# A change to a kernel

A Trainium2 kernel in raw Bass. Each change is traced through the code before it is run; then its result is given, and at the end why.

## The inputs

From the reference program:

~~~python
kernel_name = 'mk_gnn_resnorm_d2_gnn_r8_460da1'
~~~

The reference program's inputs, by name, type and shape:

~~~text
x: float32 [12500, 64]
src: int32 [400000]
dst: int32 [400000]
edge_attr_3: float32 [400000, 3]
L0_gnn_g: float32 [64, 192]
L0_gnn_mu: float32 [3, 3]
L0_gnn_sigma: float32 [3, 3]
L0_gnn_root_w: float32 [64, 64]
L0_gnn_bias: float32 [64]
L1_gnn_W_self1: float32 [64, 64]
L1_gnn_W_neigh1: float32 [64, 64]
L1_gnn_b1: float32 [64]
L1_gnn_W_self2: float32 [64, 64]
L1_gnn_W_neigh2: float32 [64, 64]
L1_gnn_b2: float32 [64]
~~~

## The kernel

This version passes the check below. Parts that the changes do not touch are left out, as marked.

~~~python
from contextlib import ExitStack
import concourse.bass as bass
from concourse import mybir
F32 = mybir.dt.float32
I32 = mybir.dt.int32
F16 = mybir.dt.float16
BF16 = mybir.dt.bfloat16
ALU = mybir.AluOpType
ACT = mybir.ActivationFunctionType
AX_X = mybir.AxisListType.X
P = 128
D = 64
K = 3
A = 3
LN_EPS = 1e-5
SIGMA_EPS = 1e-14
NT = 98
KB = 32
W = 4
JW = P // W
NU = JW // 2
RU = 4
U = 4
CB = KB // U
HB = NT // 2
HP = NT + 1
GW = NT * W
CW = HP * W
NW = NT * JW
AW = K * D + 1
TW = 3 * D
PK = 4096
DT = 2
T4 = 16
TM = 48
NI = (T4 - DT - 1) // 2
QC = DT + 1 + 6 * NI + 3
QM = QC + TM - T4
ORDER = list(range(DT + 1)) \
# ... lines 40 to 43 left out
LP = AT2 + 8
RE = 13896
ROWS = (1, 2, 1, 0)
RB = sum(ROWS)
T_WIN, T_B0, T_CHUNK, T_TILES, T_XT = 0, 11, 12, 12 + U, 12 + U + U // 2
PO = 256
T_X = T_XT + 1
TW_ = T_X + 2 * JW + 2
LW = JW // 2
BIG = float(1 << 23)
PIECES = 14
PARTS = ((0, 26), (26, 24), (50, 24), (74, 24))
def gnn_kernel(nc, x, src, dst, attr, g, mu, sigma, root_w, bias, w_self1, w_neigh1, b1,
               w_self2, w_neigh2, b2, out):
    N = x.shape[0]
    E = src.shape[0]
    NB = NT * KB
    GE = KB * P
    FULL = E // GE
    REST = E - FULL * GE
    LAST = N - (NT - 1) * P
    EVEN = FULL // 16 * 16
    PAD = NT * P - 1
    assert FULL == NT - 1 and 0 < REST < GE and REST % P == 0 and 0 < LAST < P and PAD >= N
    count = [nc.dram_tensor(f"count{k}", [3, n, P, NT, P], BF16).ap() for k, (_, n) in enumerate(PARTS)]
    idx_d = nc.dram_tensor("idx_d", [P, NB], I32).ap()
    cols_d = nc.dram_tensor("cols_d", [4, P, NB], F32).ap()
    tab_d = nc.dram_tensor("tab_d", [NT, TW_], I32).ap()
    win_d = nc.dram_tensor("win_d", [NT, JW], I32).ap()
    with ExitStack() as ctx:
        def sb(name, shape, dt=F32):
            return ctx.enter_context(nc.sbuf_tensor(name, shape, dt))
        def sem(name):
            return ctx.enter_context(nc.semaphore(name))
# ... lines 78 to 85 left out
        o = 2 * KB * D
        wgath = rE[:, o:o + 2 * CB * AW].rearrange("p (s b a) -> p s b a", s=2, a=AW)
        o += 2 * CB * AW
        onehot = rE[:, o:o + 2 * CB * P].rearrange("p (s b n) -> p s b n", s=2, n=P)
        o += 2 * CB * P
        comp = rE[:, o:o + RU * 4 * CW // 2].bitcast(F16).rearrange("p (r b c) -> p r b c", r=2 * RU, b=2)
        o_lo = o + RU * 4 * CW // 2
# ... lines 93 to 173 left out
        zero = sb("zero", [P, 2 * P], BF16)
        local = sb("local", [P, CB])
        bound = sb("bound", [P, NT])
        rcnt = tri
        bias_t = sb("bias_t", [P, 3, D])
        w0 = sb("w0", [P, 2, D])
        w1 = sb("w1", [P, D])
        w2 = sb("w2", [P, D])
        stat = sb("stat", [P, 4, NT])
        eps_t = sb("eps_t", [P, 1])
        bmx = sb("bmx", [P, KB])
        bmn = sb("bmn", [P, KB])
        sca = sb("sca", [P, 2, KB])
        scb = sb("scb", [P, 2, KB])
        top = sb("top", [P, 2])
        rowa = sb("rowa", [1, 2, P])
        rowb = sb("rowb", [1, 2, P])
        wi = sb("wi", [P, 2, KB], I32)
        wf = sb("wf", [P, 2, KB])
        cf = sb("cf", [P, 2, U])
        ci = sb("ci", [P, 2, U], I32)
        both, behind2, merged_i, parts_i, parts = sca, bmx, winw, wi, wf
        win_p = bmn
        pw = [ctx.enter_context(nc.psum_tensor(f"pw{i}", [P, 2, 512], F32)) for i in range(4)]
        pb = [pw[i // 2][:, i % 2, :] for i in range(8)]
        pu = [pw[0], pw[1], pw[3]]
        sums = pb[4:6]
        extra = pb[6]
        s_load = {k: sem(f"s_load_{k}") for k in ("src", "dst", "attr")}
        s_pad = sem("s_pad")
        s_const = sem("s_const")
        s_pre = sem("s_pre")
        s_wt = sem("s_wt")
        s_v = sem("s_v")
        s_nat = [sem(f"s_nat{f}") for f in range(5)]
        s_tr = sem("s_tr")
        s_evv = sem("s_evv")
        s_eva = sem("s_eva")
        s_sq = sem("s_sq")
        s_top = sem("s_top")
        s_hit = sem("s_hit")
        s_same = sem("s_same")
        a_mrg = sem("a_mrg")
        s_hist = sem("s_hist")
        s_pre_t = sem("s_pre_t")
        s_tile = sem("s_tile")
        s_tabw = sem("s_tabw")
        s_src = sem("s_src")
        s_out0 = sem("s_out0")
        s_outw = sem("s_outw")
        s_tabs = sem("s_tabs")
        s_bound = sem("s_bound")
        s_cfg = sem("s_cfg")
        s_root = sem("s_root")
        s_tick = [sem(f"s_tick{k}") for k in range(5)]
        a_idx = [sem(f"a_idx{s}") for s in range(2)]
        a_col = sem("a_col")
        a_g = [[sem(f"a_g{s}{u}") for u in range(U)] for s in range(2)]
        a_wg = sem("a_wg")
        a_wgd = sem("a_wgd")
        a_land = sem("a_land")
        a_loc = sem("a_loc")
        a_oh = [sem(f"a_oh{s}") for s in range(2)]
        a_comb = [sem(f"a_comb{s}") for s in range(2)]
        a_add = sem("a_add")
        a_base = sem("a_base")
        a_chunk = sem("a_chunk")
        a_list = sem("a_list")
        a_hand = sem("a_hand")
        a_ones = sem("a_ones")
        a_pair = sem("a_pair")
        a_used = sem("a_used")
        a_evac = sem("a_evac")
        a_bnd = sem("a_bnd")
        a_st = [sem(f"a_st{s}") for s in range(2)]
        f_tab = sem("f_tab")
        x_rdy = sem("x_rdy")
        x_used = sem("x_used")
        x_add = sem("x_add")
        f_dig = sem("f_dig")
        f_st = [sem(f"f_st{k}") for k in range(len(PARTS))]
        f_step = sem("f_step")
        f_done = sem("f_done")
        e_clr = sem("e_clr")
        e_x = sem("e_x")
        e_xc = sem("e_xc")
        e_res = sem("e_res")
        e_cat = sem("e_cat")
        e_tr = sem("e_tr")
        e_ca = sem("e_ca")
        e_mm = sem("e_mm")
        e_z = sem("e_z")
        e_y = sem("e_y")
        e_st = sem("e_st")
        e_sd = sem("e_sd")
        e_T = sem("e_T")
        e_nrm = sem("e_nrm")
        d_ld = [[sem(f"d_ld{s}{h}") for h in range(2)] for s in range(2)]
        d_fr = [[sem(f"d_fr{s}{h}") for h in range(2)] for s in range(2)]
        dn = [{k: sem(f"d{n}_{k}") for k in ("sum", "cat", "tr", "ca", "mm", "post", "sd", "out0", "out1", "T")}
              for n in range(2)]
        d_st = sem("d_st")
        d_var = sem("d_var")
        block = ctx.enter_context(nc.Block())
        FIELDS = 5
        nats = [src_nat, dst_nat] + [w_nat[:, k, :] for k in range(K)]
        stages = [src_st, dst_col] + [wst[:, k, :] for k in range(K)]
        QUADS = KB // 4
        def evacuate(eng, n, done):
            f, q = divmod(n, QUADS)
            eng.wait_ge(s_tr, n + 1)
            o = stages[f].rearrange("p (g k) -> p k g", k=KB)[:, 4 * q:4 * q + 4, :]
            i = pb[n % 4][:, 0:4 * NT].rearrange("p (k g) -> p k g", k=4)
            (eng.copy if eng is nc.scalar else eng.tensor_copy)(o, i).then_inc(done, 1)
        def on_act(n):
            return n < 2 * QUADS or n % 2 == 1
        def done_act(n):
            return sum(on_act(m) for m in range(n + 1))
        def done_dve(n):
            return sum(not on_act(m) for m in range(n + 1))
        FIX = {n: f for f, n in enumerate(sorted({n for _, n in PARTS}))}
        assert len(FIX) == 2
        MU_DONE, ID_DONE, H_DONE = 1, 4, 7
        NORM = ((11, 0, 28), (18, 28, 56), (25, 56, 84), (27, 84, NT))
        def loaded(eng, row, lo, hi, names):
            return nc.values_load_multi_w_load_instructions(
                row, engines=[eng], min_val=lo, max_val=hi,
                skip_runtime_bounds_check_because="the tables hold counts of the shapes")[1]
        @block.sync
        def _(sp):
            sp.wait_ge(s_pad, 1)
            for flat, nat, name in ((src, src_nat, "src"), (dst, dst_nat, "dst")):
                sp.dma_start(nat[0:EVEN, :].bitcast(I32), flat[0:EVEN * GE].rearrange("(g e) -> g e", e=GE)).then_inc(s_load[name], 16)
                for q in range(EVEN, NT):
                    n = GE if q < FULL else REST
                    sp.dma_start(nat[q:q + 1, 0:n].bitcast(I32).rearrange("o (k e) -> o k e", e=P),
                                 flat[q * GE:q * GE + n].rearrange("(o k e) -> o k e", o=1, e=P)).then_inc(s_load[name], 16)
            sp.wait_ge(s_eva, QUADS)
            sp.dma_start(idx_d, src_st).then_inc(s_src, 16)
            sp.wait_ge(s_eva, 2 * QUADS)
            sp.dma_start(cols_d[0], dst_col).then_inc(s_out0, 16)
            sp.wait_ge(s_src, 16)
            def load_idx(q):
                at = ORDER[q] * KB
                sp.dma_start(idx[:, q % 2, :], idx_d[:, at:at + KB]).then_inc(a_idx[q % 2], 16)
            def load_cols(q):
                s, at = q % 2, ORDER[q] * KB
                sp.wait_ge(a_col, q * 32 + 1)
                sp.dma_start(cols[:, s], cols_d.rearrange("f p b -> p f b")[:, :, at:at + KB]).then_inc(a_col, 16)
                sp.dma_start(tab[0:1, s * TW_:(s + 1) * TW_], tab_d[ORDER[q]:ORDER[q] + 1, :]).then_inc(a_col, 16)
            for q in range(2):
                load_idx(q)
            for k in range(K):
                sp.dma_start(w0[(k % 2) * D:(k % 2) * D + D, k // 2, :], g[:, k * D:(k + 1) * D]).then_inc(s_wt, 16)
            sp.dma_start(w0[D:2 * D, 1, :], root_w).then_inc(s_wt, 16)
            sp.dma_start(w1[0:D, :], w_self1).then_inc(s_wt, 16)
            sp.dma_start(w1[D:2 * D, :], w_neigh1).then_inc(s_wt, 16)
            sp.dma_start(w2[0:D, :], w_self2).then_inc(s_wt, 16)
            sp.dma_start(w2[D:2 * D, :], w_neigh2).then_inc(s_wt, 16)
            sp.wait_ge(s_tabw, 1)
            sp.dma_start(tab_d, tabw[0:NT, :]).then_inc(s_tabs, 16)
            sp.dma_start(win_d, winw[0:NT, :]).then_inc(s_tabs, 16)
            for k in range(K):
                sp.wait_ge(s_eva, done_act((k + 3) * QUADS - 1))
                sp.wait_ge(s_evv, done_dve((k + 3) * QUADS - 1))
                sp.dma_start(cols_d[1 + k], wst[:, k, :]).then_inc(s_outw, 16)
            sp.wait_ge(s_outw, 16 * K)
            sp.wait_ge(s_out0, 16)
            sp.wait_ge(s_tabs, 32)
            sp.sem_inc(a_col, 1)
            for q in range(2):
                load_cols(q)
            for u in range(U):
                sp.wait_ge(a_g[0][u], 16 * CB)
            load_idx(2)
            def tile_of(c, t):
                return c.rearrange("t p h n -> p t h n")[:, bass.ds(t, 1)]
            for s in range(2):
                sp.sem_inc(a_st[s], 1)
            for q in range(NT):
                part = max(k for k, (base, _) in enumerate(PARTS) if ORDER[q] >= base)
                sp.wait_ge(a_bnd, q + 1)
                if q + 2 < NT:
                    sp.wait_ge(a_list, q + 1)
                    load_cols(q + 2)
                if q + 1 < NT:
                    for u in range(U):
                        sp.wait_ge(a_g[1 - q % 2][u], 16 * CB * ((q + 1) // 2 + 1))
                if q + 3 < NT:
                    load_idx(q + 3)
                sp.wait_ge(a_evac, q * NU + (NU + 2))
                sp.dma_start(tile_of(count[part][0], ORDER[q] - PARTS[part][0]), stage[:, q % 2, None, 0:NT, :]).then_inc(a_st[q % 2], 16)
            sp.wait_ge(e_clr, 1)
            sp.dma_start(x_all[:, 0:NT - 1, :], x[0:(NT - 1) * P, :].rearrange("(t p) d -> p t d", p=P)).then_inc(e_x, 16)
            sp.dma_start(x_all[0:LAST, NT - 1, :], x[(NT - 1) * P:N, :]).then_inc(e_x, 16)
            sp.wait_ge(s_cfg, 5)
            planes = sp.value_load(cfg[0:1, 2:3], min_val=1, max_val=3)
            pieces = sp.value_load(cfg[0:1, 4:5], min_val=1, max_val=PIECES)
            tiles = {n: sp.value_load(cfg[0:1, f:f + 1], min_val=1, max_val=n) for n, f in FIX.items()}
            fixed = sp.alloc_register("fixed")
            sp.reg_mov(fixed, 1)
            sent = [sp.alloc_register(f"sent{part}") for part in range(len(PARTS))]
            for part, (base, n) in enumerate(PARTS):
                sp.reg_mov(sent[part], 1)
                with sp.Fori(0, tiles[n], 1) as c:
                    v = nc.s_assert_within(sp.snap(c - tiles[n] + n, min_val=0, max_val=n - 1), 0, n - 1,
                                           skip_runtime_bounds_check_because="the last tiles of a part")
                    sp.dma_start(ftab[0:1, :], win_d[bass.ds(v + base, 1), :]).then_inc(f_tab, 16)
                    sp.wait_ge(f_dig, sp.snap(fixed, min_val=1, max_val=NT + 1))
                    sp.sem_inc(s_tick[4], 1)
                    with sp.Fori(0, pieces, 1) as pc:
                        for k in range(2):
                            sp.dma_start(
                                tile_of(count[part][1 + k], v)[:, :, bass.ds(pc * (NT // PIECES), NT // PIECES), :],
                                stage[:, k, None, bass.ds(pc * (NT // PIECES), NT // PIECES), :]).then_inc(f_st[part], 16)
                        sp.reg_add(sent[part], sent[part], 32)
                    sp.reg_add(fixed, fixed, 1)
            for s in range(2):
                sp.wait_ge(a_st[s], 1 + 16 * (NT // 2))
            for part in range(len(PARTS)):
                sp.wait_ge(f_st[part], sp.snap(sent[part], min_val=1, max_val=1 << 24))
                sp.sem_inc(s_tick[4], 1)
            free = [sp.alloc_register(f"free{s}") for s in range(2)]
            for s in range(2):
                sp.reg_mov(free[s], 1)
            def load_counts(part, t, s):
                with sp.Fori(0, planes, 1) as pl:
                    for h in range(2):
                        sp.wait_ge(d_fr[s][h], sp.snap(free[s], min_val=1, max_val=6 * NT))
                        sp.dma_start(ring[:, s, None, None, h * HB:(h + 1) * HB, :],
                                     count[part].rearrange("l t p h n -> p l t h n")[:, bass.ds(pl, 1), bass.ds(t, 1), h * HB:(h + 1) * HB, :]
                                     ).then_inc(d_ld[s][h], 16)
                    sp.reg_add(free[s], free[s], 1)
            for _ in range(2):
                for part, (base, n) in enumerate(PARTS):
                    with sp.Fori(0, n // 2, 1) as i:
                        for s in range(2):
                            load_counts(part, i * 2 + s, s)
            for s in range(2):
                sp.wait_ge(dn[1][f"out{s}"], 16 * (NT // 2) + 16)
        @block.gpsimd
        def _(pool):
            pool.iota(iota[:], [[1, P]], base=0, channel_multiplier=0, allow_small_or_imprecise_dtypes=True).then_inc(s_const, 1)
            pool.wait_ge(s_const, 1)
            pool.iota(pidx[:], [[1, 1]], base=0, channel_multiplier=1, allow_small_or_imprecise_dtypes=True).then_inc(s_const, 1)
            pool.wait_ge(s_const, 2)
            pool.iota(iperm[:], [[1, NT], [NT, W]], base=0, channel_multiplier=0, allow_small_or_imprecise_dtypes=True).then_inc(s_const, 1)
            pool.wait_ge(s_const, 3)
            pool.iota(tile128[:], [[P, NT]], base=0, channel_multiplier=0, allow_small_or_imprecise_dtypes=True).then_inc(s_const, 1)
            pool.wait_ge(s_const, 4)
            pool.iota(tile_g[:], [[-GW * JW, NT]], base=0, channel_multiplier=0, allow_small_or_imprecise_dtypes=True).then_inc(s_const, 1)
            pool.wait_ge(s_const, 5)
            pool.iota(win_g[:], [[-GW, JW]], base=0, channel_multiplier=0, allow_small_or_imprecise_dtypes=True).then_inc(s_const, 1)
            pool.wait_ge(s_v, H_DONE)
            pool.wait_ge(s_src, 16)
            pool.sem_inc(a_wg, 2 * U)
            pool.sem_inc(a_wgd, 2 * U)
            with pool.Fori(0, NT // 2, 1) as i:
                for s in range(2):
                    pool.wait_ge(a_idx[s], 16 * (i + 1))
                    for u in range(U):
                        pool.wait_ge(a_wg, 2 * U * i + (U * s + u + 1))
                        pool.sem_inc(s_tick[1], 1)
                        pool.wait_ge(a_wgd, 2 * U * i + (U * s + u + 1))
                        pool.sem_inc(s_tick[1], 1)
                        for b in range(CB):
                            pool.indirect_dma_start(
                                out=gath[:, s, u * CB + b, :], out_offset=None, in_=x,
                                in_offset=bass.IndirectOffsetOnAxis(ap=idx[:, s, u * CB + b:u * CB + b + 1], axis=0),
                            ).then_inc(a_g[s][u], 16)
                        if u == U - 1:
                            pool.wait_ge(a_g[s][u], 16 * CB * (i + 1))
                            pool.sem_inc(s_tick[1], 1)
        @block.scalar
        def _(act):
            act.dma_start(musig[:, 0, :], mu.rearrange("k a -> (k a)").partition_broadcast(P)).then_inc(s_pre, 16)
            act.dma_start(musig[:, 1, :], sigma.rearrange("k a -> (k a)").partition_broadcast(P)).then_inc(s_pre, 16)
            act.wait_ge(s_pad, 2)
            act.dma_start(attr_nat[0:EVEN], attr[0:EVEN * GE, :].rearrange("(g e) a -> g e a", e=GE)).then_inc(s_load["attr"], 16)
            for q in range(EVEN, NT):
                n = GE if q < FULL else REST
                act.dma_start(attr_nat[q:q + 1, 0:n, :].rearrange("o (k e) a -> o k (e a)", e=P),
                              attr[q * GE:q * GE + n, :].rearrange("(o k e) a -> o k (e a)", o=1, e=P)).then_inc(s_load["attr"], 16)
            for j, b in enumerate((bias, b1, b2)):
                act.dma_start(bias_t[:, j, :], b.partition_broadcast(P)).then_inc(s_wt, 16)
            for n in range(2 * QUADS):
                evacuate(act, n, s_eva)
            act.wait_ge(s_load["attr"], 16 * (NT - EVEN + 1))
            act.wait_ge(s_v, MU_DONE)
            for j in range(K * A):
                if j:
                    act.wait_ge(s_sq, 2 * j)
                act.activation(sq_nat, attr_nat[:, :, j % A], ACT.Square,
                               bias=consts[0:NT, 0, j:j + 1]).then_inc(s_sq, 1)
            act.wait_ge(s_sq, 2 * K * A)
            for k in range(K):
                act.activation(w_nat[:, k, :], w_nat[:, k, :], ACT.Exp).then_inc(s_nat[2 + k], 1)
            for n in range(2 * QUADS, FIELDS * QUADS):
                if on_act(n):
                    evacuate(act, n, s_eva)
            act.sem_inc(a_evac, 2)
            act.sem_inc(a_chunk, 2)
            def rows(s, u, v):
                for b in range(sum(ROWS[:v]), sum(ROWS[:v + 1])):
                    bb = u * CB + b
                    for k in range(K):
                        ins = act.activation(wgath[:, u % 2, b, k * D:(k + 1) * D], gath[:, s, bb, :], ACT.Copy,
                                             scale=cols[:, s, 1 + k, bb:bb + 1])
                    if b == RB - 1:
                        ins.then_inc(a_wg, 1)
            places = [act.alloc_register(f"place{k}") for k in range(T_B0)]
            def copied(m, s, part=None):
                if not part:
                    act.wait_ge(a_mrg, m * 8 + 2)
                    act.sem_inc(s_tick[2], 1)
                    act.load(places, tab[0:1, s * TW_:s * TW_ + T_B0])
                for j in range(JW) if part is None else range(8 * part, 8 * part + 8):
                    v = act.snap(places[T_WIN + j // 3], min_val=0, max_val=(1 << 24) - 1)
                    at = nc.s_assert_within(act.snap(v // PO ** (j % 3) % PO, min_val=0, max_val=AT2), 0, AT2,
                                            skip_runtime_bounds_check_because="the tables hold places of two columns")
                    ins = act.copy(both[:, :, j], gm[:, bass.ds(at, 2)])
                if part is None or part == 3:
                    ins.then_inc(a_mrg, 1)
            def windows(i, s, last=False, merged=None, m=None):
                act.wait_ge(a_st[s], 16 * i + 1)
                act.sem_inc(s_tick[2], 1)
                for u in range(U):
                    ahead = u < U - 1 or not last
                    s2, u2 = (s, u + 1) if u < U - 1 else (1 - s, 0)
                    i2 = i if (u < U - 1 or s == 0) else i + 1
                    if ahead:
                        act.wait_ge(a_chunk, 2 * U * i + (U * s + u + 2))
                        act.sem_inc(s_tick[2], 1)
                        if u2 == 0:
                            act.wait_ge(a_col, 64 * i2 + (32 * s2 + 33))
                            act.sem_inc(s_tick[2], 1)
                        act.wait_ge(a_g[s2][u2], 16 * CB * (i2 + 1))
                        act.sem_inc(a_land, 1)
                    for jj in range(4):
                        j = 4 * u + jj
                        act.wait_ge(a_used, 2 * NU * i + (s * NU + j + RU + 1))
                        act.copy(stage[:, s, :, j * 2 * W:(j + 1) * 2 * W].rearrange("p h (w n) -> p w h n", w=2),
                                 pu[j % 3][:, :, 0:CW].rearrange("p w (h n) -> p w h n", n=W)).then_inc(a_evac, 1)
                        if ahead:
                            rows(s2, u2, jj)
                        if merged == "run" and j == NU - 4:
                            copied(m, 1 - s)
                        if merged == "parts" and 7 <= j < 11:
                            copied(m, 1 - s, j - 7)
            act.wait_ge(a_ones, 1)
            act.wait_ge(a_col, 33)
            act.wait_ge(a_g[0][0], 16 * CB)
            act.sem_inc(a_land, 1)
            for v in range(4):
                rows(0, 0, v)
            windows(0, 0)
            windows(0, 1)
            windows(1, 0, False, "parts", 0)
            with act.Fori(0, NI, 1) as i:
                windows(i * 3 + 1, 1)
                windows(i * 3 + 2, 0, False, "parts", i * 4 + 1)
                windows(i * 3 + 2, 1, False, "parts", i * 4 + 2)
                windows(i * 3 + 3, 0)
                windows(i * 3 + 3, 1, False, "parts", i * 4 + 3)
                windows(i * 3 + 4, 0, False, "parts", i * 4 + 4)
            windows(QC // 2 - 2, 1)
            windows(QC // 2 - 1, 0, False, "parts", 4 * NI + 1)
            windows(QC // 2 - 1, 1)
            with act.Fori(0, (QM - QC) // 2 - 1, 1) as i:
                for s in range(2):
                    windows(i + QC // 2, s)
            windows(QM // 2 - 1, 0)
            windows(QM // 2 - 1, 1, False, "run", QM - TM)
            with act.Fori(0, (NT - QM) // 2 - 1, 1) as i:
                for s in range(2):
                    windows(i + QM // 2, s, False, "parts", i * 2 + (QM - TM + 1 + s))
            windows(NT // 2 - 1, 0, False, "parts", NT - 1 - TM)
            windows(NT // 2 - 1, 1, True)
            def deviation_of(b, lo, hi):
                act.wait_ge(e_st, b + 1)
                act.activation(stat[:, 2, lo:hi], stat[:, 1, lo:hi], ACT.Sqrt, bias=eps_t[:], scale=1.0 / D).then_inc(e_sd, 1)
            def rows_of(c):
                s, n = c % 2, min(4, NT - 4 * c)
                act.copy(cat0[:, s, 0:n, K * D:2 * P], x_all[:, 4 * c:4 * c + n, :]).then_inc(e_xc, 1)
            act.wait_ge(e_x, 32)
            act.wait_ge(f_done, 1)
            rows_of(0)
            rows_of(1)
            for c in range(25):
                s, n = c % 2, min(4, NT - 4 * c)
                act.wait_ge(e_tr, c + 1)
                if c >= 2:
                    act.wait_ge(e_mm, c - 1)
                for h in range(2):
                    ins = act.copy(catT0[:, s, h, 0:n, :], pb[2 * s + h][:, 0:n * P].rearrange("p (t q) -> p t q", q=P))
                ins.then_inc(e_ca, 1)
                if c + 2 < 25:
                    rows_of(c + 2)
                for b, (at, lo, hi) in enumerate(NORM):
                    if c == at:
                        deviation_of(b, lo, hi)
                act.wait_ge(e_z, c + 1)
                if c >= 2:
                    act.wait_ge(e_res, c - 1)
                act.activation(y0[:, s, 0:n, :], z0[:, s, 0:n, :], ACT.Silu).then_inc(e_y, 1)
            for b, (at, lo, hi) in enumerate(NORM):
                if at >= 25:
                    deviation_of(b, lo, hi)
            for n in range(2):
# ... lines 583 to 586 left out
                def transposed(t, s):
                    act.wait_ge(m["tr"], t + 3)
                    act.wait_ge(m["mm"], t + 1)
                    act.copy(catT[:, s, :], pb[2 + s][:, 0:P]).then_inc(m["ca"], 1)
                def deviation(t, s, last=False):
                    act.wait_ge(d_var, t + 1)
                    act.activation(sd, bag[:, 1:2], ACT.Sqrt, bias=eps_t[:], scale=1.0).then_inc(m["sd"], 1)
                    act.wait_ge(m["post"], t + 3)
                    if last:
                        act.dma_start(out[(NT - 1) * P:N, :], ot[0:LAST, s, :]).then_inc(m[f"out{s}"], 16)
                    else:
                        act.dma_start(out[bass.ds(t * P, P), :], ot[:, s, :]).then_inc(m[f"out{s}"], 16)
                transposed(0, 0)
# ... lines 600 to 610 left out
        def _(pe):
            pe.wait_ge(s_v, ID_DONE)
            waits = {0: s_nat[0], 1: s_nat[1], 2: s_nat[2], 3: s_nat[3], 4: s_nat[4]}
            def field(f):
                pe.wait_ge(waits[f], 1)
                for q in range(QUADS):
                    n = f * QUADS + q
                    if n >= 4:
                        pe.wait_ge(s_eva, done_act(n - 4))
                        if done_dve(n - 4):
                            pe.wait_ge(s_evv, done_dve(n - 4))
                    for j in range(4):
                        t = pe.transpose(pb[n % 4][:, j * NT:(j + 1) * NT],
                                         nats[f][:, (4 * q + j) * P:(4 * q + j + 1) * P], ident[0:NT, 0:NT])
                    t.then_inc(s_tr, 1)
# ... lines 626 to 665 left out
            def part_of(word, c, size, top):
                v = pe.snap(word, min_val=0, max_val=(1 << 24) - 1)
                return pe.snap(v // size if c else v % size, min_val=1, max_val=top)
            def pairs(bank, many, slot, before):
                ins = pe.matmul(bank[:, 0:1], zero[:, 0:P], zero[:, 0:1], start=True, stop=False, skip_group_check=True)
# ... lines 671 to 682 left out
            def rest(many):
                pe.wait_ge(x_add, pe.snap(xk, min_val=1, max_val=1 << 24))
                pairs(extra, many, lambda q: q % RU + RU, None)
                pe.reg_add(xk, xk, 1)
            def chunk(t, s, u):
                if u == 0:
                    pe.wait_ge(a_col, 32 * t + 33)
                    pe.sem_inc(s_tick[0], 1)
                    pe.load(words, tab[0:1, bass.ds(s * TW_ + T_TILES, T_X + 1 - T_TILES)])
                many = part_of(words[u // 2], u % 2, P, NT)
                pe.wait_ge(a_wg, U * t + (2 * U + u + 1))
                pe.sem_inc(s_tick[0], 1)
                pe.wait_ge(a_wgd, U * t + (2 * U + u + 1))
                pe.sem_inc(s_tick[0], 1)
                side = u % 2
                with pe.Fori(0, many, 1):
                    k = pe.snap(oh[side], min_val=1, max_val=1 << 24)
                    pe.wait_ge(a_oh[side], k + 1)
                    for bb in range(CB):
                        ins = pe.matmul(sums[side][:, 0:AW], onehot[:, side, bb, :], wgath[:, side, bb, :],
                                        start=(bb == 0), stop=(bb == CB - 1))
                    ins.then_inc(a_comb[side], 1)
                    pe.reg_add(oh[side], oh[side], 1)
            def evacuated(t, n):
                if n == 0:
                    pe.wait_ge(a_evac, t * NU + 2)
                elif n >= 3:
                    pe.wait_ge(a_evac, t * NU + n)
# ... lines 711 to 727 left out
            def next_of(t):
                return pe.snap((t + 1) % 2, min_val=0, max_val=1)
            def first_tile(t):
                s = pe.snap(t % 2, min_val=0, max_val=1)
                pe.wait_ge(a_col, 32 * t + 33)
                pe.sem_inc(s_tick[0], 1)
                for u in range(U):
                    if u % 2 == 0:
                        pe.load(many_w, tab[0:1, bass.ds(s * TW_ + (T_X + u // 2 * LW), LW)])
                    for n in range(u * NU // U, (u + 1) * NU // U):
                        evacuated(t, n)
                        pe.sem_inc(s_tick[0], 1)
                        for w in range(2):
                            pairs(pu[n % 3][:, w, :], part_of(many_w[(2 * n + w) % LW], 1, PK, NB // 2), lambda q: q % (2 * RU),
                                  a_chunk if n % (NU // U) == 2 and w == 0 else None)
                        pe.matmul(pu[n % 3][:, 1, 0:1], zero[:, 0:P], zero[:, 0:1], start=False, stop=False,
                                  skip_group_check=True).then_inc(a_used, 1)
# ... lines 745 to 747 left out
            def listed(s):
                with pe.Fori(0, pe.snap(xn, min_val=1, max_val=JW), 1) as e:
                    v = pe.snap(xw, min_val=JW, max_val=(1 << 24) - 1)
                    rest(pe.snap(v // JW, min_val=1, max_val=NB // 2))
                    pe.load([xw], tab[0:1, bass.ds(s * TW_ + e * 2 + (T_X + 2), 1)])
                pe.sem_inc(a_list, 1)
            def tile_counts(t, pairs_w, late=True, s=None):
                other = next_of(t) if s is None else 1 - s
                s = pe.snap(t % 2, min_val=0, max_val=1) if s is None else s
                for u in range(U):
                    for n in range(u * NU // U, (u + 1) * NU // U):
                        if late and n == 2:
                            pe.wait_ge(x_add, pe.snap(xk, min_val=1, max_val=1 << 24))
                            pe.sem_inc(s_tick[0], 1)
                        unit(t, n, pairs_w)
                        if late and n == 2 // max(1, pairs_w) - 1:
# ... lines 764 to 791 left out
            for part, (base, n) in enumerate(PARTS):
                with pe.Fori(0, tiles[n], 1):
                    pe.wait_ge(f_tab, pe.snap(fixed, min_val=16, max_val=16 * NT + 16))
                    pe.sem_inc(s_tick[0], 1)
                    with pe.Fori(0, wins, 1) as c:
                        w = nc.s_assert_within(pe.snap(c - wins + JW, min_val=0, max_val=JW - 1), 0, JW - 1,
# ... lines 798 to 805 left out
            def turned(c):
                s, n = c % 2, min(4, NT - 4 * c)
                pe.wait_ge(e_cat, c + 1)
                pe.wait_ge(e_xc, c + 1)
                if c >= 2:
                    pe.wait_ge(e_ca, c - 1)
                for h in range(2):
                    for t in range(n):
                        ins = pe.transpose(pb[2 * s + h][:, t * P:(t + 1) * P], cat0[:, s, t, h * P:(h + 1) * P], ident[:])
                ins.then_inc(e_tr, 1)
            def weighted(c):
                s, n = c % 2, min(4, NT - 4 * c)
                pe.wait_ge(e_ca, c + 1)
                if c >= 2:
                    pe.wait_ge(e_z, c - 1)
                for t in range(n):
                    for h in range(2):
                        ins = pe.matmul(pb[6 + s][:, t * D:(t + 1) * D], catT0[:, s, h, t, :], w0[:, h, :],
                                        start=(h == 0), stop=(h == 1))
                ins.then_inc(e_mm, 1)
# ... lines 826 to 855 left out
                def turn(t, s):
                    pe.wait_ge(m["cat"], t + 1)
                    pe.wait_ge(m["ca"], t + 1)
                    pe.transpose(pb[2 + s][:, 0:P], cat[:, s, :], ident[:]).then_inc(m["tr"], 1)
                def apply(t, s):
                    pe.wait_ge(m["ca"], t + 3)
                    pe.wait_ge(m["post"], t + 1)
                    pe.matmul(pb[4 + s][:, 0:D], catT[:, s, :], weights[:], start=True, stop=True).then_inc(m["mm"], 1)
# ... lines 864 to 875 left out
        def _(dve):
            chain = [0]
            def link(ins):
                chain[0] += 1
                ins.then_inc(s_v, 1)
                dve.wait_ge(s_v, chain[0])
            V = nc.vector
# ... lines 883 to 931 left out
            def scan(a, b, size, rows):
                step = 1
                while step < size:
                    V.tensor_tensor(b[rows, 0, step:size], a[rows, 0, step:size], a[rows, 0, 0:size - step], ALU.max)
                    V.tensor_copy(b[rows, 0, 0:step], a[rows, 0, 0:step])
                    V.tensor_tensor(b[rows, 1, 0:size - step], a[rows, 1, 0:size - step], a[rows, 1, step:size], ALU.max)
                    link(V.tensor_copy(b[rows, 1, size - step:size], a[rows, 1, size - step:size]))
                    a, b = b, a
                    step *= 2
                return a
# ... lines 942 to 971 left out
            def gauss(j):
                k, a = divmod(j, A)
                dve.wait_ge(s_sq, 2 * j + 1)
                if a == 0:
                    V.tensor_scalar(w_nat[:, k, :], sq_nat, consts[0:NT, 3, j:j + 1], None, ALU.mult).then_inc(s_sq, 1)
                else:
                    V.scalar_tensor_tensor(w_nat[:, k, :], sq_nat, consts[0:NT, 3, j:j + 1], w_nat[:, k, :],
                                           ALU.mult, ALU.add).then_inc(s_sq, 1)
# ... lines 980 to 990 left out
            def running(a, b):
                step = 1
                while step < JW:
                    V.tensor_tensor(b[:, :, step:JW], a[:, :, step:JW], a[:, :, 0:JW - step], ALU.add)
                    link(V.tensor_copy(b[:, :, 0:step], a[:, :, 0:step]))
                    a, b = b, a
                    step *= 2
                return a
# ... lines 999 to 1091 left out
            def add_sums(k, side):
                done = dve.snap(cs[side], min_val=1, max_val=1 << 24)
                a = acc[:, bass.ds(dve.snap(prev[side], min_val=0, max_val=NT - 1), 1), :].rearrange("p t a -> p (t a)")
                dve.wait_ge(a_comb[side], done)
                dve.wait_ge(a_add, k)
                V.tensor_tensor(a, sums[side][:, 0:AW], a, ALU.add).then_inc(a_add, 1)
            def ones_of(r, b, base):
                one = isinstance(r, int)
                V.tensor_tensor(lo1h[:, r] if one else lo1h[:, bass.ds(r, 1)].rearrange("p o c b -> p (o c) b"), iota_2[:],
                                locol[:, bass.ds(b, 2)][:, None, :].broadcast_to([P, P, 2]), ALU.is_equal)
                for h in range(2):
                    out_c = comp[:, r, h, 0:GW] if one else comp[:, bass.ds(r, 1), h, 0:GW].rearrange("p o c -> p (o c)")
                    if isinstance(base, float):
                        ins = V.tensor_scalar(out_c, iperm[:], base, gcol[:, bass.ds(b + h, 1)], ALU.add, ALU.is_equal)
                    else:
                        ins = V.tensor_scalar(out_c, iperm[:], gcol[:, bass.ds(b + h, 1)], base, ALU.subtract, ALU.is_equal)
                return ins
            def ones_at(r, j, at, even):
                V.tensor_tensor(lo1h[:, r], iota_2[:], lr[:, None, bass.ds(even, 2)].broadcast_to([P, P, 2]), ALU.is_equal)
                for h in range(2):
                    ins = V.tensor_scalar(comp[:, r, h, 0:GW], iperm[:], float(GW * j), gr[:, bass.ds(at + h, 1)],
                                          ALU.add, ALU.is_equal)
                return ins
            def pairs_of(b0, many, base, free, slot):
                with dve.Fori(0, many, 1) as c:
                    q = dve.snap(xr, min_val=1, max_val=1 << 24)
                    r = slot(q)
                    dve.wait_ge(x_used, q + free)
                    b = nc.s_assert_within(b0 + c * 2, 0, NB, skip_runtime_bounds_check_because="b0 + 2 many <= NB + 1")
                    ones_of(r, b, base).then_inc(x_rdy, 1)
                    dve.reg_add(xr, xr, 1)
            def rest_of(b0, many, base):
                pairs_of(b0, many, base, RU, lambda q: q % RU + RU)
            def rest_used():
                dve.wait_ge(x_used, dve.snap(xr, min_val=1, max_val=1 << 24) + (2 * RU - 1))
            words = [dve.alloc_register(f"word{k}") for k in range(T_X + 2)]
            def part_of(word, c, size, low, top):
                v = dve.snap(word, min_val=0, max_val=(1 << 24) - 1)
                return dve.snap(v // size if c else v % size, min_val=low, max_val=top)
            def slot_of(t):
                return dve.snap(t % 2, min_val=0, max_val=1) if not isinstance(t, int) else t % 2
            def words_of(t, s):
                dve.wait_ge(a_col, t * 32 + 33)
                dve.sem_inc(s_tick[3], 1)
                dve.load(words, tab[0:1, bass.ds(s * TW_, T_X + 2)])
            def prepare(t, s, u):
                dve.wait_ge(a_land, U * t + (u + 1))
                dve.sem_inc(s_tick[3], 1)
                dve.wait_ge(a_chunk, U * t + (u + 1))
                dve.sem_inc(s_tick[3], 1)
                n, side = CB - RB, u % 2
                here = cols[:, bass.ds(s, 1), :, u * CB:(u + 1) * CB].rearrange("p o f b -> p (o f) b")
                V.tensor_tensor(wgath[:, side, RB:CB, 0:K * D].rearrange("p b (k d) -> p b k d", d=D),
                                gath[:, bass.ds(s, 1), u * CB + RB:(u + 1) * CB, :].rearrange("p o b d -> p (o b) d")[:, :, None, :]
                                .broadcast_to([P, n, K, D]),
                                here[:, 1:1 + K, RB:CB].rearrange("p k b -> p b k")[:, :, :, None].broadcast_to([P, n, K, D]),
                                ALU.mult).then_inc(a_wgd, 1)
                first = part_of(words[T_CHUNK + u], 0, P, 0, NT - 1)
                many = part_of(words[T_CHUNK + u], 1, P, 1, NT)
                with dve.Fori(0, many, 1) as c:
# ... lines 1152 to 1159 left out
                    dve.wait_ge(a_loc, k)
                    V.tensor_tensor(onehot[:, side], iota[:, None, :].broadcast_to([P, CB, P]),
                                    local[:, :, None].broadcast_to([P, CB, P]),
                                    ALU.is_equal).then_inc(a_oh[side], 1)
                    dve.reg_mov(prev[side], tile)
                    dve.reg_add(cs[side], cs[side], 1)
                    dve.reg_add(ck, ck, 1)
            def tile_base(t):
                return tile_g[:, t:t + 1] if isinstance(t, int) else tile_g[:, bass.ds(t, 1)]
            def at_hand(q, t, pairs_w):
                dve.wait_ge(a_pair, q * NU)
                n = (AT1, AT2)[pairs_w - 1]
                b0 = nc.s_assert_within(dve.snap(words[T_B0], min_val=0, max_val=NB - n), 0, NB - n,
                                        skip_runtime_bounds_check_because="the tables hold batches up to NB - n")
                for k in range(2):
                    V.tensor_copy(lr[:, k * LP:k * LP + n], locol[:, bass.ds(b0 + k, n)])
                V.tensor_scalar(gr[:, 0:n], gcol[:, bass.ds(b0, n)], tile_base(t), None, ALU.add).then_inc(a_hand, 1)
                dve.wait_ge(a_hand, q + (1 - DT))
            def merge_step(m, k):
                dve.wait_ge(a_mrg, m * 8 + k)
            def merge_ahead(q, t, m, s):
                dve.wait_ge(a_col, q * 32 + 33)
                dve.sem_inc(s_tick[3], 1)
                dve.load(many_w[0:1], tab[0:1, bass.ds(s * TW_ + T_B0, 1)])
                b0 = nc.s_assert_within(dve.snap(many_w[0], min_val=0, max_val=NB - AT1), 0, NB - AT1,
                                        skip_runtime_bounds_check_because="the tables hold batches up to NB - AT1")
                V.tensor_scalar(gm[:, 0:AT1], gcol[:, bass.ds(b0, AT1)], tile_base(t), float(P), ALU.add, ALU.mult).then_inc(a_mrg, 1)
                merge_step(m, 1)
                V.tensor_tensor(gm[:, 0:AT1], gm[:, 0:AT1], locol[:, bass.ds(b0, AT1)], ALU.add).then_inc(a_mrg, 1)
# ... lines 1189 to 1201 left out
            def merged_counts(q, t, s=None, behind=2, following=None):
                other = slot_of(q + 1) if s is None else 1 - s
                s = slot_of(q) if s is None else s
                dve.wait_ge(a_pair, q * NU)
                V.tensor_copy(parts[:], parts_i[:]).then_inc(a_hand, 1)
                words_of(q, s)
                dve.wait_ge(a_hand, q + (1 - DT))
                for u in range(U):
                    for n in range(u * NU // U, (u + 1) * NU // U):
                        free = n + 1 if behind < 2 else max(n + 1, min(n + 3, 4))
                        dve.wait_ge(a_used, q * NU + free)
                        r = 2 * n % (2 * RU)
# ... lines 1214 to 1228 left out
            def merge_between(n, q, following, other):
                t, m = following
                if n == 6:
                    merge_ahead(q + 1, t, m, other)
                if n == NU - 2:
                    merge(m)
            def base_of(q, t):
                V.tensor_scalar(wbase[:], win_g[:], tile_base(t), None, ALU.add).then_inc(a_base, 1)
                dve.wait_ge(a_base, q + 1)
                dve.sem_inc(s_tick[3], 1)
            def bound_of(t, s):
                V.tensor_reduce(bound[:, t:t + 1] if isinstance(t, int) else bound[:, bass.ds(t, 1)],
                                stage[:, bass.ds(s, 1), NT, :].rearrange("p o n -> p (o n)"), AX_X, ALU.max).then_inc(a_bnd, 1)
            def first_tile(t):
# ... lines 1243 to 1245 left out
                for u in range(U):
                    if u % 2 == 0:
                        dve.load(many_w, tab[0:1, bass.ds(s * TW_ + (T_X + u // 2 * LW), LW)])
                    for n in range(u * NU // U, (u + 1) * NU // U):
                        for w in range(2):
                            word = many_w[(2 * n + w) % LW]
                            pairs_of(part_of(word, 0, PK, 0, NB - 2), part_of(word, 1, PK, 1, NB // 2),
                                     float(GW * (2 * n + w)) if t == 0 else wbase[:, 2 * n + w:2 * n + w + 1], 0, lambda q: q % (2 * RU))
                        if n % (NU // U) == 1:
                            prepare(t, s, u)
                dve.wait_ge(a_evac, t * NU + (NU + 2))
                dve.sem_inc(s_tick[3], 1)
                bound_of(t, s)
            def listed(t, s):
                with dve.Fori(0, dve.snap(xn, min_val=1, max_val=JW), 1) as e:
# ... lines 1261 to 1263 left out
                    dve.wait_ge(a_used, t * NU + (NU + RU))
                    dve.sem_inc(s_tick[3], 1)
                    rest_of(b0, many, wbase[:, bass.ds(j, 1)])
                    dve.load(xw, tab[0:1, bass.ds(s * TW_ + e * 2 + (T_X + 2), 2)])
# ... lines 1268 to 1274 left out
            def tile_counts(q, t, pairs_w, late=True, s=None, following=None):
                other = slot_of(q + 1) if s is None else 1 - s
                s = slot_of(q) if s is None else s
                words_of(q, s)
                at_hand(q, t, pairs_w)
# ... lines 1280 to 1309 left out
            def by_merge(m):
                return m + TM, m
# ... lines 1312 to 1355 left out
            for part, (base, n) in enumerate(PARTS):
                dve.sem_inc(f_st[part], 1)
                dve.reg_mov(sent, 1)
                with dve.Fori(0, tiles[n], 1) as c:
                    v = nc.s_assert_within(dve.snap(c - tiles[n] + (base + n), min_val=base, max_val=base + n - 1), base, base + n - 1,
                                           skip_runtime_bounds_check_because="the last tiles of a part")
                    dve.wait_ge(f_st[part], dve.snap(sent, min_val=1, max_val=1 << 24))
                    dve.sem_inc(s_tick[3], 1)
                    dve.wait_ge(f_tab, dve.snap(fixed, min_val=16, max_val=16 * NT + 16))
                    dve.sem_inc(s_tick[3], 1)
                    with dve.Fori(0, wins, 1) as cw:
                        w = nc.s_assert_within(dve.snap(cw - wins + JW, min_val=0, max_val=JW - 1), 0, JW - 1,
# ... lines 1368 to 1372 left out
                        dve.wait_ge(f_step, q)
                        dve.sem_inc(s_tick[3], 1)
                        rest_of(dve.snap(word % PK, min_val=0, max_val=NB - 2), dve.snap(word // PK, min_val=1, max_val=NB // 2), fbase[:])
                        rest_used()
# ... lines 1377 to 1387 left out
                        dve.wait_ge(x_add, dve.snap(xk, min_val=1, max_val=1 << 24))
                        dve.sem_inc(s_tick[3], 1)
                    dve.sem_inc(f_dig, 1)
                    dve.reg_add(fixed, fixed, 16)
                    with dve.Fori(0, pieces, 1):
                        dve.reg_add(sent, sent, 32)
                dve.wait_ge(f_st[part], dve.snap(sent, min_val=1, max_val=1 << 24))
                dve.sem_inc(s_tick[3], 1)
            dve.sem_inc(f_done, 1)
            link(V.tensor_scalar(rcnt[:], acc[:, :, K * D], 1.0, None, ALU.max))
# ... lines 1398 to 1400 left out
            GR = [(c, c % 2, min(4, NT - 4 * c)) for c in range(25)]
            def scale(c, s, n):
                if c >= 2:
                    dve.wait_ge(e_tr, c - 1)
                V.tensor_tensor(cat0[:, s, 0:n, 0:K * D], acc[:, 4 * c:4 * c + n, 0:K * D],
                                rcnt[:, 4 * c:4 * c + n, None].broadcast_to([P, n, K * D]), ALU.mult).then_inc(e_cat, 1)
            def biased(c, s, n):
                dve.wait_ge(e_mm, c + 1)
                V.tensor_tensor(z0[:, s, 0:n, :], pb[6 + s][:, 0:n * D].rearrange("p (t d) -> p t d", d=D),
                                bias_t[:, 0:1, :].broadcast_to([P, n, D]), ALU.add).then_inc(e_z, 1)
            def residual(c, s, n):
                dve.wait_ge(e_y, c + 1)
                V.tensor_tensor(acc[:, 4 * c:4 * c + n, 0:D], y0[:, s, 0:n, :], x_all[:, 4 * c:4 * c + n, :], ALU.add).then_inc(e_res, 1)
            def normed_part(b, part):
# ... lines 1415 to 1417 left out
                def wide(k):
                    return stat[:, k, lo:hi, None].broadcast_to([P, hi - lo, D])
# ... lines 1420 to 1435 left out
                elif part == 5:
                    link(V.tensor_tensor(h1, h0, T1[:, lo:hi, 0, :], ALU.subtract))
                else:
                    link(V.tensor_copy(T1[:, lo:hi, 1, :], h1))
                    link(V.tensor_tensor(T1[:, lo:hi, 2, :], h1, T1[:, lo:hi, 1, :], ALU.subtract))
# ... lines 1441 to 1443 left out
            PARTS_N = 7
# ... lines 1445 to 1459 left out
            for n in range(2):
# ... lines 1461 to 1464 left out
                def average(t, s):
                    dve.reg_add(seen[s], seen[s], planes)
                    dve.wait_ge(d_fr[s][1], dve.snap(seen[s], min_val=1, max_val=1 << 24))
                    dve.wait_ge(m["tr"], t + 1)
                    V.tensor_reduce(tot[:, s, :], pb[s][:, 0:TW].rearrange("p (c d) -> p d c", c=3), AX_X, ALU.add).then_inc(m["sum"], 1)
                    dve.wait_ge(m["sum"], t + 3)
                    V.tensor_scalar(cat[:, s, D:2 * D], tot[:, s, :], rcnt[:, bass.ds(t, 1)] if not isinstance(t, int) else rcnt[:, t:t + 1],
                                    None, ALU.mult)
                    V.tensor_reduce(cat[:, s, 0:D], tile_of(table, t), AX_X, ALU.add).then_inc(m["cat"], 1)
                def tile_of(tb, t):
                    one = tb[:, t:t + 1] if isinstance(t, int) else tb[:, bass.ds(t, 1)]
                    return one.rearrange("p o c d -> p (o d) c")
                def piece_of(tb, t, c):
                    one = tb[:, t:t + 1, c, :] if isinstance(t, int) else tb[:, bass.ds(t, 1), c, :]
                    return one.rearrange("p o d -> p (o d)")
                def hidden(t, s, i):
                    dve.wait_ge(m["mm"], t + 3)
                    V.tensor_tensor(zt, pb[4 + s][:, 0:D], bias_t[:, 1, :], ALU.add).then_inc(d_st, 1)
                    dve.wait_ge(d_st, t * 4 + 1)
                    V.tensor_scalar(piece_of(T2, t, 0), zt, 0.0, None, ALU.max).then_inc(d_st, 1)
                    dve.wait_ge(d_st, t * 4 + 2)
                    dve.wait_ge(m["post"], t + 2)
                    V.scalar_tensor_tensor(rt, zt, 0.0, piece_of(T2, t, 0), ALU.max, ALU.subtract).then_inc(d_st, 1)
                    dve.wait_ge(d_st, t * 4 + 3)
                    V.tensor_copy(piece_of(T2, t, 1), rt).then_inc(d_st, 1)
                    dve.wait_ge(d_st, t * 4 + 4)
                    V.tensor_tensor(piece_of(T2, t, 2), rt, piece_of(T2, t, 1), ALU.subtract).then_inc(m["post"], 1)
                def normed(t, s, i):
# ... lines 1493 to 1501 left out
                    dve.wait_ge(d_st, t * 4 + (base + 3))
                    dve.sem_inc(s_tick[3], 1)
                    V.bn_aggr(bag, bst).then_inc(d_var, 1)
                    dve.wait_ge(m["sd"], t + 1)
# ... lines 1506 to 1521 left out
_INS = ["x", "src", "dst", "edge_attr_3", "L0_gnn_g", "L0_gnn_mu", "L0_gnn_sigma", "L0_gnn_root_w", "L0_gnn_bias",
        "L1_gnn_W_self1", "L1_gnn_W_neigh1", "L1_gnn_b1", "L1_gnn_W_self2", "L1_gnn_W_neigh2", "L1_gnn_b2"]
def kernel(**inputs):
# ... lines 1525 to 1529 left out
    for name in _INS:
        a = np.ascontiguousarray(inputs[name])
        arrays[f"in_{name}"] = a
        args.append(nc.dram_tensor(f"in_{name}", a.shape, mybir.dt.from_np(a.dtype), kind="ExternalInput").ap())
    shape = arrays["in_x"].shape
    args.append(nc.dram_tensor("out", shape, F32, kind="ExternalOutput").ap())
# ... lines 1536 to 1539 left out
~~~

## The check

Each version is built for the chip and then run in the instruction-level simulator with its race detector on. The run must end, and the outputs must be finite and agree with the reference within bounds. A version can fail by a data race, a semaphore race, a deadlock, NaN or inf, wrong values, a read of memory that it has not written, or a refusal by the build. The simulator fills memory that was never written with NaN and refuses most reads of bytes that still belong to an earlier tile.

## Change 1, to the kernel above

~~~diff
--- before.py
+++ after.py
@@ -229,6 +229,7 @@
         a_idx = [sem(f"a_idx{s}") for s in range(2)]
         a_col = sem("a_col")
         a_g = [[sem(f"a_g{s}{u}") for u in range(U)] for s in range(2)]
+        a_gl = [[sem(f"a_gl{s}{u}") for u in range(U)] for s in range(2)]
         a_wg = sem("a_wg")
         a_wgd = sem("a_wgd")
         a_land = sem("a_land")
@@ -344,7 +345,8 @@
             for q in range(2):
                 load_cols(q)
             for u in range(U):
-                sp.wait_ge(a_g[0][u], 16 * CB)
+                sp.wait_ge(a_g[0][u], 16 * (CB - 1))
+                sp.wait_ge(a_gl[0][u], 16)
             load_idx(2)
             def tile_of(c, t):
                 return c.rearrange("t p h n -> p t h n")[:, bass.ds(t, 1)]
@@ -358,7 +360,8 @@
                     load_cols(q + 2)
                 if q + 1 < NT:
                     for u in range(U):
-                        sp.wait_ge(a_g[1 - q % 2][u], 16 * CB * ((q + 1) // 2 + 1))
+                        sp.wait_ge(a_g[1 - q % 2][u], 16 * (CB - 1) * ((q + 1) // 2 + 1))
+                        sp.wait_ge(a_gl[1 - q % 2][u], 16 * ((q + 1) // 2 + 1))
                 if q + 3 < NT:
                     load_idx(q + 3)
                 sp.wait_ge(a_evac, q * NU + (NU + 2))
@@ -440,10 +443,9 @@
                             pool.indirect_dma_start(
                                 out=gath[:, s, u * CB + b, :], out_offset=None, in_=x,
                                 in_offset=bass.IndirectOffsetOnAxis(ap=idx[:, s, u * CB + b:u * CB + b + 1], axis=0),
-                            ).then_inc(a_g[s][u], 16)
-                        if u == U - 1:
-                            pool.wait_ge(a_g[s][u], 16 * CB * (i + 1))
-                            pool.sem_inc(s_tick[1], 1)
+                            ).then_inc(a_g[s][u] if b < CB - 1 else a_gl[s][u], 16)
+                        pool.wait_ge(a_g[s][u], 16 * (CB - 1) * (i + 1))
+                        pool.sem_inc(s_tick[1], 1)
         @block.scalar
         def _(act):
             act.dma_start(musig[:, 0, :], mu.rearrange("k a -> (k a)").partition_broadcast(P)).then_inc(s_pre, 16)
@@ -507,7 +509,8 @@
                         if u2 == 0:
                             act.wait_ge(a_col, 64 * i2 + (32 * s2 + 33))
                             act.sem_inc(s_tick[2], 1)
-                        act.wait_ge(a_g[s2][u2], 16 * CB * (i2 + 1))
+                        act.wait_ge(a_g[s2][u2], 16 * (CB - 1) * (i2 + 1))
+                        act.wait_ge(a_gl[s2][u2], 16 * (i2 + 1))
                         act.sem_inc(a_land, 1)
                     for jj in range(4):
                         j = 4 * u + jj
@@ -522,7 +525,8 @@
                             copied(m, 1 - s, j - 7)
             act.wait_ge(a_ones, 1)
             act.wait_ge(a_col, 33)
-            act.wait_ge(a_g[0][0], 16 * CB)
+            act.wait_ge(a_g[0][0], 16 * (CB - 1))
+            act.wait_ge(a_gl[0][0], 16)
             act.sem_inc(a_land, 1)
             for v in range(4):
                 rows(0, 0, v)
~~~

### Trace

1. The hunks in order.
   - Semaphore list: a 2 by 4 array `a_gl` is added, eight new semaphores.
   - Sync prologue: `a_g[0][u]` is awaited at 16·7 = 112 instead of 128, and `a_gl[0][u]` at 16, before `load_idx(2)`.
   - Sync tile loop: `a_g[1 - q % 2][u]` at 112·((q+1)//2+1), plus `a_gl` at 16·((q+1)//2+1).
   - GpSimd loop: the gather with b = 7 increments `a_gl[s][u]`, the others `a_g[s][u]`. The wait on `a_g` now follows every u, with a tick, where it formerly followed u = 3 only and covered all eight gathers.
   - ScalarE `windows`: two waits before `sem_inc(a_land, 1)`.
   - ScalarE prologue: two waits before the first `a_land` increment.
   Buffers concerned: `gath`, `idx`, and through `a_land` the reads of `gath` by VectorE.

2. Semaphore room. `s_load` through `s_v` give 8, `s_nat` makes 13, the next seven make 20, `a_mrg` 21, `s_hist` to `s_root` 32, `s_tick` 37, `a_idx` and `a_col` 40, `a_g` 48, `a_wg` to `a_loc` 52, `a_oh` and `a_comb` 56, `a_add` to `a_bnd` 66, `a_st` 68, the f and x names 79, the e names 93, `d_ld` and `d_fr` 101, `dn` 121, `d_st` and `d_var` 123. With eight more the printed names reach 131. The Trainium skill (overview) gives 256 per core, so a large margin remains.

3. Counts. With KB = 32 and U = 4, CB = 8. For each (i, s, u), b = 0..6 add 7·16 = 112 to `a_g[s][u]`, and b = 7 adds 16 to `a_gl[s][u]`. After trip i the totals are 112(i+1) and 16(i+1). At i = 0: 112 and 16; at i = 24: 2800 and 400; at i = 48: 5488 and 784. Every changed wait uses 16·(CB−1)·(trip+1) or 16·(trip+1). A wait left at a multiple of 128 on `a_g` would hang. The printed users of `a_g` are the two in Sync, the one in GpSimd and the two in ScalarE, and all five are altered. VectorE's `prepare` orders through `a_land`; a middle part of it is left out, but the printed head waits on `a_land` and `a_chunk`.

4. Can a partial count pass a wait? The Trainium skill (DMA page) warns that two DMAs in flight on one semaphore can fill each other's count. Seven gathers share `a_g[s][u]`, but the wait is for the whole sum of 112, which needs every one of the seven. An eighth increment could only come from trip i+1. `a_gl` holds a single DMA per trip. The question is therefore whether trip i+1 can issue before the waits of trip i are met.

5. Trip i+1 against ScalarE. GpSimd waits `pool.wait_ge(a_wg, 2 * U * i + (U * s + u + 1))` with an initial `sem_inc(a_wg, 2 * U)`. For (i+1, s, u) the target is 8(i+1)+4s+u+1, so 8i+4s+u+1 real increments: the `rows` call of exactly (i, s, u). Take i = 1, s = 0, u = 0: target 9, one real increment, that of the prologue `rows(0, 0, v)`. It comes after `act.wait_ge(a_gl[0][0], 16)`. For (i=1, s=1, u=2) the target is 15, seven real increments, the seventh being (0, 1, 2), made in `windows(0, 1)` at u = 1 with s2, u2 = 1, 2 after both waits. Thus the new semaphore is fully met and observed before the next DMA that increments it is issued.

6. Trip i+1 against Sync. `load_idx(2)` follows all four pairs of waits for slot 0, and GpSimd's trip 1 of slot 0 waits `a_idx[0]` ≥ 32, which needs that load. In the loop at q = 0 the slot is 1, values 112 and 16, then `load_idx(3)` into slot 1. At q = 1 the slot is 0, values 224 and 32, tile 2 with i = 1. At q = 94 slot 1 is awaited at 112·48 and `load_idx(97)` follows. At q = 95 and 96 only the waits run, with 112·49 and 16·49, which are the final totals. The overwrite of `idx` therefore comes after all eight gathers of each u that read it, including b = 7 through `a_gl`.

7. The removed part of the GpSimd wait: the last gather of u = 3 is no longer awaited by GpSimd. Does a reader of its bytes, `gath[:, s, 31, :]`, rely on that? The row b = 7 of each u is read by VectorE (`u * CB + RB:(u + 1) * CB`, RB = 4), behind `dve.wait_ge(a_land, U * t + (u + 1))`. `act.sem_inc(a_land, 1)` stands after both waits, and a wait holds ScalarE's sequencer. Each `a_land` count is thus released with all eight gathers landed. ScalarE's own `rows` read b = 0..3, covered by the `a_g` wait.

8. Writing over `gath`. The gather of trip i+1 waits both `a_wg` (ScalarE's reads) and `a_wgd` (VectorE's reads), counts unchanged. The earlier write of b = 7 by trip i is ordered too, since the readers waited for it. No two writes of row 7 can be in flight together.

9. Deadlock. The new wait after each u needs only seven gathers already issued on GpSimd itself; nothing that these need comes after it. So it holds GpSimd for a finite time. ScalarE's added wait needs the eighth gather, issued before GpSimd's own wait. No cycle is formed: GpSimd never waits for something that depends on a later gather.

10. Outstanding software-generated descriptors. Formerly the three groups u = 0..2 could stay pending with u = 3, 32 gathers in all. Now each group waits for its first seven, so at most the unawaited last gathers remain, limited to eight by the `a_wg` chain, plus seven: 15. The load on the ring does not grow.

11. Two waits in a row before an increment in ScalarE's runtime loop, with no `s_tick` between. Could one be lost? `transposed` puts `act.wait_ge(m["tr"], t + 3)` and `act.wait_ge(m["mm"], t + 1)` in succession on the same engine, so the form is one the builder accepts; each call is its own wait on a distinct semaphore. The added tick on GpSimd raises `s_tick[1]` from 18 to 24 per trip, 1176 at the end, below counts such as 5488 used elsewhere. No printed wait reads `s_tick`.

12. Operands: the gathers keep their shapes, addresses and engine; only the completion target is chosen by a Python condition on b. Nothing new is allocated in SBUF or PSUM.

13. Weighing. Every path from a gather to a reader or overwriter passes both semaphores, with counts agreeing on all trips. The riskiest new access is the read of row b = 7 after GpSimd dropped its wait for it; `act.wait_ge(a_gl[s2][u2], 16 * (i2 + 1))` before `act.sem_inc(a_land, 1)` closes it. The residue is `prepare`'s left-out lines and how the builder places consecutive waits. The forecast is a pass.

Verdict before the run: it passes the check (chance of passing: 88 in 100).

### Result

The version passed the check. It also gave the right result on a Trainium2 chip.

## Why change 1 passed

A near version failed with a semaphore race:

~~~text
SemaphoreRace: Pool (I-2189) waits for semaphore $140 a_g00 >= 112, which can be met by Pool (I-2162) (incremented it to 16), Pool (I-2165) (incremented it to 32), Pool (I-2168) (incremented it to 48), Pool (I-2171) (incremented it to 64), Pool (I-2174) (incremented it to 80), Pool (I-2177) (incremented it to 96), Pool (I-2180) (incremented it to 112) and also by Pool (I-2165) (incremented it to 32), Pool (I-2168) (incremented it to 48), Pool (I-2171) (incremented it to 64), Pool (I-2174) (incremented it to 80), Pool (I-2177) (incremented it to 96), Pool (I-2180) (incremented it to 112), Pool (I-2183) (incremented it to 128): on hardware the wait may pass after either.
~~~

From that version to this one (the hunks that bear on the fault; 3 others are left out):

~~~diff
--- before.py
+++ after.py
@@ -230,4 +230,5 @@
         a_col = sem("a_col")
         a_g = [[sem(f"a_g{s}{u}") for u in range(U)] for s in range(2)]
+        a_gl = [[sem(f"a_gl{s}{u}") for u in range(U)] for s in range(2)]
         a_wg = sem("a_wg")
         a_wgd = sem("a_wgd")
@@ -441,6 +444,6 @@
                                 out=gath[:, s, u * CB + b, :], out_offset=None, in_=x,
                                 in_offset=bass.IndirectOffsetOnAxis(ap=idx[:, s, u * CB + b:u * CB + b + 1], axis=0),
-                            ).then_inc(a_g[s][u], 16)
-                        pool.wait_ge(a_g[s][u], 16 * CB * i + 16 * (CB - 1))
+                            ).then_inc(a_g[s][u] if b < CB - 1 else a_gl[s][u], 16)
+                        pool.wait_ge(a_g[s][u], 16 * (CB - 1) * (i + 1))
                         pool.sem_inc(s_tick[1], 1)
         @block.scalar
@@ -507,5 +510,6 @@
                             act.wait_ge(a_col, 64 * i2 + (32 * s2 + 33))
                             act.sem_inc(s_tick[2], 1)
-                        act.wait_ge(a_g[s2][u2], 16 * CB * (i2 + 1))
+                        act.wait_ge(a_g[s2][u2], 16 * (CB - 1) * (i2 + 1))
+                        act.wait_ge(a_gl[s2][u2], 16 * (i2 + 1))
                         act.sem_inc(a_land, 1)
                     for jj in range(4):
~~~

The riskiest place is GpSimd's wait after each group, because it passes before the group's last gather has landed. `.then_inc(a_g[s][u] if b < CB - 1 else a_gl[s][u], 16)` keeps it right. `a_g[s][u]` gets seven increments of 16 per trip, and `pool.wait_ge(a_g[s][u], 16 * (CB - 1) * (i + 1))` asks for all seven, so 112 on the first trip has one meaning.

In the near version all eight gathers incremented `a_g[s][u]`, while Pool waited for `16 * CB * i + 16 * (CB - 1)`. The message shows `a_g00 >= 112` met either by I-2162 to I-2180 or by I-2165 to I-2183: any seven of eight. The Trainium skill's DMA page gives the same rule: DMAs finish independently, and two in flight on one semaphore can fill each other's count. The deciding rule is thus in the message and supported by that page.

Row b = 7 stays safe because ScalarE executes `act.wait_ge(a_gl[s2][u2], 16 * (i2 + 1))` before `act.sem_inc(a_land, 1)`, on which VectorE's `prepare` waits. The next trip's increments cannot mix in, since they wait on `a_wg`, which `rows` raises after those waits. The near version on a chip: not run.

The trace in hindsight. The forecast was right. Step 4 decided it: 112 needs every one of the seven increments, and `a_gl` holds one DMA per trip. Step 5 keeps the next trip out.

Step 10 is right about the old code: "32 gathers in all". The old wait was on u = 3, issued last in the slot, and by the DMA page each engine's +1 lands after that engine's earlier writes, on all 16 engines for GpSimd's DMAs, so the 24 gathers of u = 0..2 had landed too before the 32 of the next slot. The new bound of 15 is right, so its conclusion holds.

Step 2's 131 names recount correctly, but the message numbers the forty-first name $140, so the margin is likely smaller than "large"; the successful build settles the room. The pass also settles step 11's doubt about consecutive waits. Step 7 rests on `prepare`, partly left out, though its wait and read are printed.

To carry over. When a wait is meant to cover only some of several DMAs in flight on one semaphore, check that its value is the sum of every increment possible by then, apart from those ordered after the increments it counts. Otherwise the excluded DMA needs such an order or its own semaphore, awaited before its data is read.
